# A change to a kernel

A Trainium2 kernel in raw Bass. Each change is traced through the code before it is run; then its result is given, and at the end why.

## The inputs

From the reference program:

~~~python
kernel_name = 'mk_seq_postln_d1_jaxref_r8_6f9bcb'
~~~

The reference program's inputs, by name, type and shape:

~~~text
L0_attn_x: float32 [4, 512, 256]
L0_attn_A_log: float32 [256, 16]
L0_attn_D: float32 [256]
L0_attn_W_x: float32 [96, 256]
L0_attn_W_dt: float32 [256, 64]
L0_attn_b_dt: float32 [256]
L0_ffn_router_w: float32 [256, 8]
L0_ffn_w1: float32 [8, 256, 1024]
L0_ffn_w2: float32 [8, 512, 256]
L0_ffn_w_gate: float32 [256, 1024]
L0_ffn_w_up: float32 [256, 1024]
L0_ffn_w_down: float32 [1024, 256]
~~~

## The kernel

This version passes the check below. Parts that the changes do not touch are left out, as marked.

~~~python
from contextlib import ExitStack
import numpy as np
import concourse.bass as bass
from concourse import mybir
P = 128
NB = 4
L = 512
T = NB * L
D = 256
DT = D // P
NS = 16
GC = P // NS
NG = D // GC
NQ = NG // 4
R = 64
XR = R + 2 * NS
TT = L // P
E = 8
INTER = 512
SI = 1024
NI = SI // P
NBLK = (2 * T) // P + E - 1
REGION = T + P
NLIST = E * REGION + P
ROW = D + 2
TRASH = T
EPS = 1e-5
# ... lines 28 to 31 left out
ACT = mybir.ActivationFunctionType
ALU = mybir.AluOpType
AX = mybir.AxisListType.X
ds = bass.ds
PREP = ["dp", "z0", "z1", "B", "C"]
FIRST_QUAD = ["x0", "x1", "x2", "x3"]
RING = 3
TURN = ["turn0", "turn1"]
GATES = [f"{w}{i}" for i in range(NI) for w in "gu"]
BANK = {"down0": 0, "dp": 1, "z0": 2, "z1": 1, "down1": 0, "turn0": 2, "turn1": 1, "back0": 1, "back1": 2,
        "logits": 0, "C": 1, "x0": 0, "x1": 2, "x2": 0, "x3": 2, "tokens": 1, "ranks": 0}
BANK |= {"logits": 1, "C": 2} | {f"g{i}": 2 - i % 2 for i in range(NI)} | {f"u{i}": 0 for i in range(NI)}
NWORK = 7
NRAW = 4
LATE = ["down0.1", "down0.2", "down0.3", "down0", "down1"] + [f"down1.{k}" for k in range(4)]
TENSOR_AT = {0: ["dp"], 1: ["z0"], 2: ["z1"], 4: ["turn0", "turn1"], 5: ["down0.1", "down0.2"], 6: ["down0.3"],
             7: ["down1.0"], 8: ["down1.1"], 9: ["back0", "back1"], 10: ["down1.2"], 11: ["logits", "down1.3"],
             12: ["g0"], 13: ["tokens", "u0"], 14: ["g1"], 15: ["u1"], 16: ["g2"], 17: ["u2"], 18: ["ranks", "g3"],
             19: ["u3"], 20: ["g4"], 21: ["u4"], 22: ["g5"], 23: ["u5"], 24: ["g6"], 25: ["u6"], 26: ["g7"],
             27: ["u7"], 28: ["C"], 29: ["B"], 30: ["down0.0"]}
SCALAR_AT = {3: ["dp"], 4: ["z0"], 5: ["z1"], 7: ["soft"], 9: ["turn0", "turn1"], 12: ["back0", "back1"], 13: ["log"],
             14: ["logits"], 15: ["g0"], 16: ["twin"], 17: ["g1"], 19: ["g2"], 20: ["ex"], 21: ["g3"], 23: ["g4"],
             25: ["g5"], 27: ["g6"], 29: ["g7"], 31: ["C"]}
VECTOR_AT = {5: ["turn0", "turn1"], 9: ["down0"], 11: ["back0", "back1"], 13: ["down1"], 15: ["tokens", "first"],
             16: ["u0", "second"], 17: ["v0"], 18: ["u1"], 19: ["v1"], 20: ["u2", "ranks"], 21: ["ex", "rows", "v2"],
             22: ["u3"], 23: ["v3"], 24: ["u4"], 25: ["v4"], 26: ["u5"], 27: ["v5"], 28: ["u6"], 29: ["v6"],
             30: ["u7"], 31: ["v7"]}
POOL_AT = {6: ["rstd"], 15: ["delta"], 17: ["dx"], 19: ["tok"], 22: ["score", "rows", "scatter0"],
           23: ["scatter1"], 24: ["scatter2"], 25: ["scatter3"], 26: ["scatter4"], 27: ["scatter5"], 28: ["scatter6"],
           29: ["scatter7"]}
TENSOR_0 = {9: ["dp.0"], 10: ["dp.1"], 13: ["z0"], 14: ["z1"], 23: ["C"], 29: ["B"]}
SCALAR_0 = {12: ["dp"], 15: ["z0"], 16: ["z1"], 17: ["soft"], 20: ["log"], 26: ["C"]}
POOL_0 = {21: ["delta"], 23: ["dx"]}
SHARED_ACT = {18: 0, 21: 1, 24: 2, 27: 3}
SHARED_POOL = {(0, 25): 0, (0, 28): 1, (1, 1): 2, (1, 3): 3}
LAST_QUAD_AT = 2
Y1_AT, Y0_AT = 4, 23
RT_STEPS = 18
PREP_STEPS = PREP + ["dp.0", "dp.1", "soft", "log", "delta", "dx"]
def side_steps(tables, b, n):
    for name in tables[min(b, 1)].get(n, ()):
        m = b + (1 if name in PREP_STEPS else -2 if name in LATE else -1)
        if 0 <= m < NB:
            yield m, name
LAST, REST = NB - 1, NB - 2
AFTER = ([(REST, "down0.1"), (LAST, "quad"), (REST, "down0.2"), (REST, "down0.3"), (LAST, "turn0"), (LAST, "turn1")]
         + [(REST, f"down1.{k}") for k in range(3)]
         + [(LAST, "back0"), (LAST, "back1"), (REST, "down1.3"), (LAST, "logits"), (LAST, "g0"), (LAST, "tokens"),
            (LAST, "u0"), (LAST, "g1"), (LAST, "u1"), (LAST, "ranks")]
         + [(LAST, n) for n in GATES[4:]]
         + [(LAST, f"down{i}.{k}") for i in range(2) for k in range(4)])
def count_uses():
    held, uses = [0] * NWORK, {}
    def use(m, name, k):
        held[k] += 1
        uses[m, name] = (k, held[k])
# ... lines 88 to 90 left out
    for b in range(NB):
        for n in range(NG):
            for m, name in side_steps((TENSOR_0, TENSOR_AT), b, n):
                name, _, piece = name.partition(".")
                if piece in ("", "0") and name in BANK:
                    use(m, name, BANK[name])
    k = 1
    for m, name in AFTER:
        name, _, piece = name.partition(".")
        if name != "quad" and piece in ("", "0"):
            use(m, name, k)
            k = (k + 1) % NWORK
    return uses, held
USES, HELD = count_uses()
SCAN_ACT, SETUP_ACT, SCAN_DVE = 3, 7, 6
PACK = [("wp", DT * XR), ("bcsel", 2 * P), ("bdt", DT), ("dpar", DT), ("alog", NG), ("ysel", 4 * 32),
        ("ident", P), ("rw", DT * E), ("rev", E), ("region", E), ("expert", E), ("block", NBLK)]
COL = {}
for _name, _n in PACK:
    COL[_name] = (sum(n for _, n in COL.values()) if COL else 0, _n)
NPACK = sum(n for _, n in PACK)
def program(nc, A, out):
    acc_d = nc.dram_tensor("acc_rows", [T + P, D], F32).ap()
    dd_d = nc.dram_tensor("delta_rows", [NB, 2, DT, 4, GC, 4, L], F32).ap()
    slot_d = nc.dram_tensor("slots", [NLIST, ROW], F32).ap()
    with ExitStack() as ctx:
        top = [(nc.sbuf_base + 63) // 64 * 64]
        def at(name, shape, dt=F32, offset=None):
            size = int(np.prod(shape[1:])) * (2 if dt == BF16 else 4)
            if offset is None:
                offset = top[0]
                top[0] += (size + 31) // 32 * 32
            return nc.alloc_sbuf_tensor_at(name, shape, dt, offset=offset)
        def sem(name):
            return ctx.enter_context(nc.semaphore(name))
        pk = at("pack", [P, NPACK])
        def col(name, rows=P):
            o, n = COL[name]
            return pk[0:rows, o:o + n]
        ident = col("ident")
        rev, region = col("rev"), col("region")
# ... lines 132 to 174 left out
        th = at("th", [P, 2, L])
        sums = at("sums", [P, 2, L])
        act_offset = top[0]
        act = at("act", [P, NI, L])
        wg_hi = at("wg_hi", [P, 2, DT, SI], F32R)
        wg_lo = at("wg_lo", [P, 2, DT, SI], F32R)
        lower_raw = at("lower_raw", [P, 2, P], F32, th_offset)
        wg_raw = at("wg_raw", [P, 2, DT, SI], F32, act_offset)
        epoch = top[0]
        KB = 1024
        wide = [[at(f"wide_delta{k}", [P, 4, L], F32, epoch + 8 * k * KB) for k in range(RING)],
                [at(f"wide_dx{k}", [P, 4, L], F32, epoch + o * KB) for k, o in enumerate((32, 48, 64))]]
        h = at("h", [P, 4, L], F32, epoch + 24 * KB)
        rel = at("rel", [P, DT, L], F32, epoch + 56 * KB)
        lnt = at("lnt", [P, DT, L], F32, epoch + 60 * KB)
        rel_0 = at("rel_0", [P, DT, L], F32, epoch + 8 * KB)
        sel = at("sel", [P, 4, P], F32, epoch + 12 * KB)
        sel_r = at("sel_r", [P, 4, P], F32R, th_offset + KB)
        bb = at("bb", [P, L], F32, epoch + 14 * KB)
        hc = at("hc", [P, 8, L], F32, epoch + 72 * KB)
        xT = at("xT", [P, DT, T], F32, epoch + 88 * KB)
        cc = at("cc", [P, 2, L], F32, epoch + 104 * KB)
        top[0] = epoch + 112 * KB
        dps = at("dps", [XR, L])
        aneg = at("aneg", [P, NG])
        dp1 = at("dp1", [P, DT])
        diag = at("diag", [P, DT, P], F32, epoch + 108 * KB)
        end_scan = top[0]
        assert end_scan <= nc.sbuf_usable_end, (end_scan, nc.sbuf_usable_end)
        w1_bytes = 2 * DT * 2 * INTER * 4
        w1_offset = epoch - E // 2 * w1_bytes
        assert w1_offset == th_offset - NI * D * 4
        w1 = at("w1", [P, E, 2, DT, 2 * INTER], F32R, w1_offset)
        w2 = at("w2", [P, E, INTER // P, D], F32, epoch + 64 * KB)
        w1_raw = at("w1_raw", [P, NRAW, 2 * INTER], F32, epoch + 96 * KB)
        sg = at("sg", [P, 2, INTER], F32, epoch + 96 * KB)
        ab = at("ab", [P, 2, INTER], F32, epoch + 100 * KB)
        xb = at("xb", [P, 4, D], F32, rT_offset)
        xbT = at("xbT", [P, 2, 2, DT, P], F32R, rT_offset + 4 * KB)
        aT = at("aT", [P, 2, INTER], F32, rT_offset + 8 * KB)
        ob = at("ob", [P, 2, D], F32, xe_offset)
        top[0] = w1_offset
# ... lines 217 to 225 left out
        bank = [ctx.enter_context(nc.psum_tensor(f"bank{k}", [P, L], F32)) for k in range(8)]
        da, b_p, yp, work = bank[0:3], bank[3], bank[4], bank[5:8]
        shared_banks = [*work, *da, b_p]
        gate_p, up_p = [bank[0], bank[2]], [bank[1], bank[3]]
        xt_p, at_p, out_p = bank[4], bank[5], bank[6:8]
# ... lines 231 to 244 left out
        z_log = sem("z_log")
        delta_ready = sem("delta_ready")
        dx_ready = sem("dx_ready")
        kept = [sem("delta_kept"), sem("dx_kept")]
        wide_in = [[sem(f"wide_{w}_in{k}") for k in range(RING)] for w in ("delta", "dx")]
        first = {n: sem(f"first_{n}") for n in ("exp", "log", "delta", "dx")}
        first_kept = sem("first_dx_kept")
        expanded = sem("expanded")
        first_hi = sem("first_hi")
        first_lo = sem("first_lo")
        b_ready = sem("b_ready")
        wg_ready = sem("wg_ready")
        den_ready = sem("den_ready")
        score_ready = sem("score_ready")
        posf_ready = sem("posf_ready")
        bb_ready = sem("bb_ready")
        decay_ready = sem("decay_ready")
        bx_ready = sem("bx_ready")
        scanned = sem("scanned")
        hc_ready = sem("hc_ready")
        y_quads = sem("y_quads")
        y_taken = sem("y_taken")
        stats = sem("stats")
        bn_step = sem("bn_step")
        rs_step = sem("rs_step")
        rstd_ready = sem("rstd_ready")
        xhi_ready = sem("xhi_ready")
        picked = sem("picked")
        ex_ready = sem("ex_ready")
        rt_step = sem("rt_step")
        ent_ready = sem("ent_ready")
        scattered = sem("scattered")
        th_ready = sem("th_ready")
        sums_out = sem("sums_out")
        info_ready = sem("info_ready")
        pads_ready = sem("pads_ready")
        raw_in = [sem(f"raw_in{k}") for k in range(NRAW)]
# ... lines 282 to 308 left out
        def xn_of(k):
            return xe[:, k, :, 0:D]
        def rel_of(m):
            return rel if m else rel_0
        def score_of(k):
            return xe[:, k, :, D + 1:D + 2].squeeze(2)
        def filled(eng, m, name):
            k, u = USES[m, name]
            eng.wait_ge(full[k], u)
            return shared_banks[k]
        def drain_of(eng, m, name):
            k, u = USES[m, name]
            eng.wait_ge(drained[k], u)
        def drained_by(instr, m, name):
            instr.then_inc(drained[USES[m, name][0]], 1)
        def wide_is_in(eng, what, k):
            eng.wait_ge(wide_in[what][k % RING], 64 * ((k - (NQ, 1)[what]) // RING + 1))
        def kept_with(m):
            return 64 * DT * m, 64 * (1 + DT * m)
        def alone(eng):
            eng.sem_inc(passed, 1)
        def blocks(eng, step):
            rounds = (NBLK - 5) // 4 - 1
            for c in range(4):
                step(0, c)
            for i in range(rounds):
                for c in range(4, 8):
                    step(i, c)
            for c in range(4 * rounds + 4, NBLK):
                step(0, c)
        @block.tensor
        def _(pe):
            def fill(m, name):
                k, u = USES[m, name]
                if u > 1:
                    pe.wait_ge(drained[k], u - 1)
                elif k == 6:
                    pe.wait_ge(bx_ready, NG * NB)
                elif k >= 3:
                    pe.wait_ge(scanned, NG * NB)
                return shared_banks[k]
            def filled_by(mm, m, name):
                mm.then_inc(full[USES[m, name][0]], 1)
            def prep(m, name):
                name, _, piece = name.partition(".")
                if name == "dp":
                    pe.wait_ge(x_in, 16 * (m + 1))
                    w = shared_banks[USES[m, name][0]] if piece == "1" else fill(m, name)
                    for k in (int(piece),) if piece else range(DT):
                        mm = nc.tensor.matmul(w[0:XR, :], col("wp")[:, k * XR:(k + 1) * XR],
                                              xT[:, k, m * L:(m + 1) * L], start=(k == 0), stop=(k == DT - 1))
                elif name in ("z0", "z1"):
                    w = fill(m, name)
                    dt = int(name[1])
                    if dt == 0:
                        drain_of(pe, m, "dp")
                    mm = nc.tensor.matmul(w[:, :], col("bcsel")[0:R, dt * P:(dt + 1) * P], dps[0:R, :], start=True, stop=True)
                elif name == "B":
                    drain_of(pe, m, "dp")
                    if m > 0:
                        pe.wait_ge(bx_ready, NG * m)
                    nc.tensor.matmul(b_p[:, :], col("bcsel")[R:XR, 0:P], dps[R:XR, :], start=True,
                                     stop=True).then_inc(b_ready, 1)
                    return
                else:
                    w = fill(m, name)
                    mm = nc.tensor.matmul(w[:, :], col("bcsel")[R:XR, P:2 * P], dps[R:XR, :], start=True, stop=True)
                if piece != "0":
                    filled_by(mm, m, name)
            def sum_quad(b, k):
                pe.wait_ge(hc_ready, NG * b + 4 * k + 4)
                if b + k == 0:
                    pe.wait_ge(dconst, 4)
                if k % 4 == 0 and b + k > 0:
                    pe.wait_ge(y_taken, DT * b + k // 4)
                if k % 4 == 0:
                    nc.tensor.matmul(yp[:, :], diag[:, k // 4, :], xT[:, k // 4, b * L:(b + 1) * L], start=True,
                                     stop=False)
                for q in range(4):
# ... lines 388 to 390 left out
            def post(m, name):
# ... lines 392 to 431 left out
                elif name[0] in "gu":
                    i, side = int(name[1:]), "gu".index(name[0])
                    if m == 0 and name == "g0":
                        pe.wait_ge(wg_ready, 2 * DT)
                    w = fill(m, name)
# ... lines 437 to 454 left out
            def spread(dst, n, parts):
                dt, k, q = n // 16, n // 4 % 4, n % 4
                r = slice(32 * q, 32 * q + 32)
                for t, (which, rows) in enumerate(parts):
                    mm = nc.tensor.matmul(dst[:, :], which[r, k, :], rows[r, dt, :], start=(t == 0),
                                          stop=(t == len(parts) - 1))
                return mm
            def expand(n):
                if n == 0:
                    pe.wait_ge(first["delta"], 1)
                elif n == 4 or n == 16:
                    pe.wait_ge(first_lo, n // 16 + 1)
                if n >= 3:
                    pe.wait_ge(scanned, n - 2)
                parts = [(sel, rel_0)] if n < 4 else [(sel_r, xhi), (sel_r, xlo)]
                spread(da[n % 3], n, parts).then_inc(expanded, 1)
# ... lines 471 to 497 left out
            def turn_rows(i):
                pe.wait_ge(rows_in[i % 4], 16 * (i // 4 + 1))
                if i >= 1:
                    pe.wait_ge(xbT_ready, i)
                for dt in range(DT):
                    mm = nc.tensor.transpose(xt_p[:, dt * P:(dt + 1) * P], xb[:, i % 4, dt * P:(dt + 1) * P], ident)
                mm.then_inc(xt_full, 1)
# ... lines 505 to 522 left out
            def turn_act(i):
                pe.wait_ge(ab_ready, i + 1)
                if i >= 1:
                    pe.wait_ge(aT_ready, i)
                for k in range(INTER // P):
                    mm = nc.tensor.transpose(at_p[:, k * P:(k + 1) * P], ab[:, i % 2, k * P:(k + 1) * P], ident)
                mm.then_inc(at_full, 1)
            def down(i):
                expert = pe.value_load(info[0:1, 0, i:i + 1], min_val=0, max_val=E - 1)
                base = pe.snap(expert * (INTER // P * D))
                pe.wait_ge(aT_ready, i + 1)
                if i >= 2:
                    pe.wait_ge(ob_ready, i - 1)
                for k in range(INTER // P):
                    mm = nc.tensor.matmul(out_p[i % 2][:, 0:D], aT[:, i % 2, k * P:(k + 1) * P],
                                          w2_flat[:, ds(base + k * D, D)], start=(k == 0), stop=(k == INTER // P - 1))
                mm.then_inc(out_full, 1)
# ... lines 540 to 560 left out
        def _(se):
            act_ = nc.scalar.activation
            def prep(m, name):
# ... lines 564 to 577 left out
                elif name == "soft":
                    drain_of(se, m, "z1")
                    act_(lnt[:, :, :], lnt[:, :, :], ACT.Exp, scale=-1.0).then_inc(z_exp, 1)
                elif name == "log":
                    se.wait_ge(z_exp, m + 1)
                    act_(lnt[:, :, :], lnt[:, :, :], ACT.Ln, bias=1.0).then_inc(z_log, 1)
                else:
                    w = filled(se, m, name)
                    if m >= 2:
                        se.wait_ge(hc_ready, NG * (m - 1))
                    drained_by(act_(cc[:, m % 2, :], w[:, :], ACT.Copy), m, name)
            def post(m, name):
                if name in ("turn0", "turn1"):
                    i = int(name[4])
                    se.wait_ge(rstd_ready, m + 1)
                    if m > 0:
                        se.wait_ge(scattered, 128 * m)
                    w = filled(se, m, name)
                    for t in range(2):
                        a = act_(xe[:, 0, 2 * i + t, 0:D], w[:, t * D:(t + 1) * D], ACT.Identity,
                                 bias=nbias[:, 2 * i + t:2 * i + t + 1], scale=rstd[:, 2 * i + t:2 * i + t + 1])
                    drained_by(a, m, name)
                elif name == "twin":
                    drain_of(se, m, "turn1")
                    if m > 0:
                        if m == LAST:
                            se.wait_ge(sums_out, 16 * NB)
                        else:
                            drain_of(se, m - 1, "down1")
                    act_(xn_of(1), xn_of(0), ACT.Copy).then_inc(twin_ready, 1)
                elif name in ("back0", "back1"):
                    dt = int(name[4])
                    w = filled(se, m, name)
                    act_(xhi[:, dt, :], w[:, :], ACT.Copy).then_inc(xhi_ready, 1)
                elif name == "logits":
                    w = filled(se, m, name)
                    drained_by(act_(lgt[:, :], w[0:2 * E, :], ACT.Copy), m, name)
                elif name == "ex":
                    se.wait_ge(picked, m + 1)
                    act_(ex[:, :], gap[:, :], ACT.Exp).then_inc(ex_ready, 1)
                else:
                    i = int(name[1:])
                    w = filled(se, m, name)
                    if i >= 2:
                        drain_of(se, m, f"u{i - 2}")
                    elif m > 0:
                        drain_of(se, m - 1, f"u{i + NI - 2}")
                    act_(th[:, i % 2, :], w[:, :], ACT.Tanh, scale=0.5).then_inc(th_ready, 1)
            def take_y(b, dt):
                se.wait_ge(y_quads, NQ * b + 4 * dt + 4)
                act_(rT[:, dt, :], yp[:, :], ACT.Copy).then_inc(y_taken, 1)
            se.wait_ge(packed, 16)
            act_(aneg[:, :], col("alog"), ACT.Exp).then_inc(const_ready, 1)
            act_(rw[:, :, 0, :], col("rw").rearrange("p (k e) -> p k e", e=E), ACT.Copy).then_inc(const_ready, 1)
            se.wait_ge(lower_in, 16)
            act_(lower[:, :, :], lower_raw[:, :, :], ACT.Copy).then_inc(const_ready, 1)
            for name in ("dp", "z0", "z1"):
                prep(0, name)
            drain_of(se, 0, "z1")
            for dt in range(DT):
                act_(lnt[:, dt, :], lnt[:, dt, :], ACT.Exp, scale=-1.0).then_inc((first["exp"], z_exp)[dt], 1)
            for dt in range(DT):
                se.wait_ge((first["exp"], z_exp)[dt], 1)
                act_(lnt[:, dt, :], lnt[:, dt, :], ACT.Ln, bias=1.0).then_inc((first["log"], z_log)[dt], 1)
            se.wait_ge(b_ready, 1)
            act_(bb[:, :], b_p[:, :], ACT.Copy).then_inc(bb_ready, 1)
            act_(ex[:, :], col("alog")[:, 0:TT], ACT.Exp)
            se.wait_ge(dconst, SCAN_DVE)
            for b in range(NB):
                for n in range(NG):
                    k, q = (NG * b + n) // 4, n % 4
                    decay = da[(NG * b + n) % 3][:, :]
                    if b == 0:
                        se.wait_ge(expanded, n + 1)
                        delta = decay
                    else:
                        wide_is_in(se, 0, k)
                        se.wait_ge(scanned, NG * b + n - 2)
                        delta = wide[0][k % RING][:, q, :]
                    act_(decay, delta, ACT.Exp, scale=aneg[:, n:n + 1]).then_inc(decay_ready, 1)
                    if b + n == 0:
                        prep(0, "C")
                        act_(sel_r[:, :, :], sel[:, :, :], ACT.Copy).then_inc(first_hi, 1)
                    if b == 0 and n < DT:
                        se.wait_ge((first["delta"], delta_ready)[n], 1)
                        act_(xhi[:, n, :], rel_0[:, n, :], ACT.Copy).then_inc(first_hi, 1)
                    if n == Y1_AT and b > 0:
                        take_y(b - 1, 1)
                    if n == Y0_AT:
                        take_y(b, 0)
                    for m, name in side_steps((SCALAR_0, SCALAR_AT), b, n):
                        (prep if name in PREP_STEPS else post)(m, name)
                    if b == 0 and n in SHARED_ACT:
                        side, k = divmod(SHARED_ACT[n], DT)
                        se.wait_ge(shared_in, 16)
                        act_(wg_hi[:, side, k, :], wg_raw[:, side, k, :], ACT.Copy).then_inc(const_ready, 1)
            def split(j):
                e, k = divmod(j, DT)
                if e < E // 2:
                    se.wait_ge(early_in[e], 16)
                    if e < 2:
                        se.wait_ge(scanned, NG * NB)
                    else:
                        se.wait_ge(decay_ready, NG * NB)
                    raw = w1[:, E - 1 - e, 1, k, :].bitcast(F32)
                else:
                    se.wait_ge(raw_in[(j - E) % NRAW], 16 * ((j - E) // NRAW + 1))
                    filled(se, LAST, "u7" if e < 6 else "down1")
                    raw = w1_raw[:, (j - E) % NRAW, :]
                act_(w1[:, E - 1 - e, 0, k, :], raw, ACT.Copy).then_inc(hi_split, 1)
            for j in range(4):
                split(j)
# ... lines 690 to 701 left out
            def rows(i):
                se.wait_ge(xt_full, i + 1)
                if i >= 2:
                    se.wait_ge(up_full, i - 1)
                act_(xbT[:, i % 2, 0, :, :].rearrange("p k t -> p (k t)"), xt_p[:, 0:D],
                     ACT.Copy).then_inc(xb_hi_ready, 1)
            def silu(i):
                se.wait_ge(gate_full, i + 1)
                if i >= 2:
                    se.wait_ge(ab_ready, i - 1)
                else:
                    se.wait_ge(lo_split, E + NRAW + 1)
                act_(sg[:, i % 2, :], gate_p[i % 2][:, :], ACT.Silu).then_inc(sg_ready, 1)
            def scale(i):
                se.wait_ge(out_full, i + 1)
                se.wait_ge(list_in[i % 8], 16 * (i // 8 + 1))
                if i >= 2:
                    se.wait_ge(added, 16 * (i - 1))
                if i == 0:
                    se.wait_ge(sums_out, 16 * (NB + 1))
                act_(ob[:, i % 2, :], out_p[i % 2][:, 0:D], ACT.Copy,
                     scale=lst[:, i % 8, 1:2]).then_inc(ob_ready, 1)
            rows(0)
# ... lines 725 to 731 left out
                if i + 1 < NBLK:
                    silu(i + 1)
                if i >= 1:
                    scale(i - 1)
            scale(NBLK - 1)
            for b in range(NB - 1):
                se.wait_ge(fin_rstd, b + 1)
                for t in range(TT):
                    j = b * TT + t
                    a = act_(fin_o[:, b, t, :], fin[:, b, t, :], ACT.Identity,
                             bias=fin_nb[:, j:j + 1], scale=fin_rs[:, j:j + 1])
                a.then_inc(fin_ready, 1)
        @block.vector
        def _(ve_):
            tt = nc.vector.tensor_tensor
            chain = {"k": 0}
            def drive(k):
                b = k // NQ
                ve_.wait_ge(b_ready, b + 1)
                wide_is_in(ve_, 1, k)
                at_ = wide[1][k % RING]
                wide_b = b_p[:, :].unsqueeze(1).to_broadcast([P, 4, L])
                tt(out=at_[:, :, :], in0=at_[:, :, :], in1=wide_b, op=ALU.mult).then_inc(bx_ready, 8 if k == 1 else 4)
            def drive_first(q):
                ve_.wait_ge(bb_ready, 1)
                w = filled(ve_, 0, f"x{q}")
                drained_by(tt(out=wide[1][0][:, q, :], in0=w[:, :], in1=bb[:, :], op=ALU.mult), 0, f"x{q}")
            def scan(b, n):
                ve_.wait_ge(decay_ready, NG * b + n + 1)
                if NG * b + n < 4:
                    drain_of(ve_, 0, f"x{n}")
                else:
                    ve_.wait_ge(bx_ready, NG * b + n + 1)
                if NG * b + n >= 4:
                    ve_.wait_ge(hc_ready, NG * b + n - 3)
                nc.vector.tensor_tensor_scan(out=h[:, n % 4, :], data0=da[(NG * b + n) % 3][:, :],
                                             data1=wide[1][(NG * b + n) // 4 % RING][:, n % 4, :],
                                             initial=0.0, op0=ALU.mult, op1=ALU.add).then_inc(scanned, 1)
            def post(m, name):
                def link(instr):
                    chain["k"] += 1
                    instr.then_inc(rt_step, 1)
                    ve_.wait_ge(rt_step, RT_STEPS * m + chain["k"])
                def per_token(ap):
                    return ap.unsqueeze(2).to_broadcast([P, TT, E])
                def per_expert(ap):
                    return ap.unsqueeze(1).to_broadcast([P, TT, E])
                if name in ("turn0", "turn1"):
                    i = int(name[4])
                    w = filled(ve_, m, name)
                    for t in range(2):
# ... lines 783 to 799 left out
                elif name in ("first", "second"):
                    k = 1 if name == "second" else 0
                    src = (lg, lg2)[k]
                    if k == 0:
                        drain_of(ve_, m, "tokens")
                    link(nc.vector.tensor_reduce(out=mx[:, k, :], in_=src[:, :, :], axis=AX, op=ALU.max))
                    link(tt(out=eq[:, k], in0=src[:, :, :], in1=per_token(mx[:, k, :]), op=ALU.is_equal))
                    link(tt(out=key[:, k], in0=eq[:, k], in1=per_expert(rev), op=ALU.mult))
                    link(nc.vector.tensor_reduce(out=kk[:, k, :], in_=key[:, k], axis=AX, op=ALU.max))
                    link(tt(out=oh[:, k], in0=per_expert(rev), in1=per_token(kk[:, k, :]), op=ALU.is_equal))
                    if k == 0:
                        link(nc.vector.scalar_tensor_tensor(
                            out=lg2[:, :, :], in0=oh[:, 0], scalar=-3e38, in1=lg[:, :, :],
                            op0=ALU.mult, op1=ALU.add))
                    else:
                        link(tt(out=gap[:, :], in0=mx[:, 1, :], in1=mx[:, 0, :], op=ALU.subtract))
# ... lines 816 to 831 left out
                elif name == "rows":
                    rank = rk[:, :, :].unsqueeze(1).to_broadcast([P, 2, TT, E])
                    link(tt(out=pr[:, :, :, :], in0=oh[:, :, :, :], in1=rank, op=ALU.mult))
                    assert chain["k"] == RT_STEPS, chain
                    if m > 0:
# ... lines 837 to 839 left out
                elif name[0] == "u":
# ... lines 841 to 843 left out
                    drained_by(nc.vector.scalar_tensor_tensor(out=act[:, i, :], in0=th[:, i % 2, :], scalar=1.0,
                                                              in1=w[:, :], op0=ALU.add, op1=ALU.mult), m, name)
                elif name[0] == "v":
                    i = int(name[1:])
                    drain_of(ve_, m, f"u{i}")
                    w = filled(ve_, m, f"g{i}")
                    drained_by(nc.vector.scalar_tensor_tensor(out=act[:, i, :], in0=w[:, :], scalar=0.5,
                                                              in1=act[:, i, :], op0=ALU.mult, op1=ALU.mult),
                               m, f"g{i}")
                else:
# ... lines 854 to 871 left out
            s.then_inc(dconst, 1)
            ve_.wait_ge(const_ready, 2)
            nc.vector.tensor_scalar_mul(aneg[:, :], aneg[:, :], -1.0).then_inc(dconst, 1)
            tt(out=rw[:, :, 1, :], in0=col("rw").rearrange("p (k e) -> p k e", e=E),
               in1=rw[:, :, 0, :].bitcast(F32), op=ALU.subtract).then_inc(dconst, 1)
            ve_.wait_ge(x_in, 16)
            for dt in range(DT):
                ve_.wait_ge((first["log"], z_log)[dt], 1)
                tt(out=rel_0[:, dt, :], in0=rel_0[:, dt, :], in1=lnt[:, dt, :],
                   op=ALU.add).then_inc((first["delta"], delta_ready)[dt], 1)
                ve_.wait_ge((first["delta"], delta_ready)[dt], 1)
                tt(out=lnt[:, dt, :], in0=rel_0[:, dt, :], in1=xT[:, dt, 0:L],
                   op=ALU.mult).then_inc((first["dx"], dx_ready)[dt], 1)
            ve_.wait_ge(dconst, SCAN_DVE)
            for b in range(NB):
                for n in range(NG):
                    if b == 0 and n < 4:
                        drive_first(n)
                    elif n % 4 == 0:
                        drive((NG * b + n) // 4)
                    scan(b, n)
                    for m, name in side_steps(({}, VECTOR_AT), b, n):
                        post(m, name)
            def split(j):
                e, k = divmod(j, DT)
                ve_.wait_ge(hi_split, j + 1)
                at_ = w1[:, E - 1 - e, :, k, :]
                raw = at_[:, 1, :].bitcast(F32) if e < E // 2 else w1_raw[:, (j - E) % NRAW, :]
                tt(out=at_[:, 1, :], in0=raw, in1=at_[:, 0, :].bitcast(F32), op=ALU.subtract).then_inc(lo_split, 1)
            split(0)
            split(1)
            post(LAST, "turn0")
            post(LAST, "turn1")
            post(REST, "down0")
            ve_.wait_ge(rstd_ready, NB)
            for j in range(2, 4):
                split(j)
# ... lines 909 to 916 left out
            def info_link(instr):
                blk["k"] += 1
                instr.then_inc(info_step, 1)
                ve_.wait_ge(info_step, blk["k"])
            def by_expert(ap):
                return ap.unsqueeze(1).to_broadcast([1, NBLK, E])
            def by_block(ap):
                return ap.unsqueeze(2).to_broadcast([1, NBLK, E])
            nc.vector.tensor_copy(pads[:, :], offs[0:1, NB * TT, :]).then_inc(pads_ready, 1)
            number, expert = col("block", 1), col("expert", 1)
# ... lines 927 to 931 left out
            info_link(nc.vector.tensor_tensor_scan(out=cnt[:, 2, :], data0=cnt[:, 1, :], data1=cnt[:, 0, :],
                                                   initial=0.0, op0=ALU.mult, op1=ALU.add))
            info_link(tt(out=cnt[:, 3, :], in0=cnt[:, 2, :], in1=cnt[:, 0, :], op=ALU.subtract))
            info_link(tt(out=btw[:, :, :], in0=by_block(number), in1=by_expert(cnt[:, 2, :]), op=ALU.is_ge))
# ... lines 936 to 938 left out
            info_link(nc.vector.tensor_scalar(out=btc[:, 2, :], in0=btc[:, 0, :], scalar1=float(E - 1), scalar2=None,
                                              op0=ALU.min))
            info_link(tt(out=btw[:, :, :], in0=by_expert(expert), in1=by_block(btc[:, 2, :]), op=ALU.is_equal))
            info_link(tt(out=btw[:, :, :], in0=btw[:, :, :], in1=by_expert(cnt[:, 3, :]), op=ALU.mult))
            info_link(nc.vector.tensor_reduce(out=btc[:, 3, :], in_=btw[:, :, :], axis=AX, op=ALU.add))
            info_link(tt(out=btc[:, 4, :], in0=number, in1=btc[:, 3, :], op=ALU.subtract))
            info_link(nc.vector.tensor_scalar(out=btc[:, 5, :], in0=btc[:, 4, :], scalar1=float(P),
                                              scalar2=-float(E * REGION), op0=ALU.mult, op1=ALU.add))
            info_link(nc.vector.scalar_tensor_tensor(out=btc[:, 6, :], in0=btc[:, 2, :], scalar=float(REGION),
                                                     in1=btc[:, 5, :], op0=ALU.mult, op1=ALU.add))
            info_link(tt(out=btc[:, 7, :], in0=btc[:, 6, :], in1=btc[:, 1, :], op=ALU.mult))
            info_link(nc.vector.tensor_copy(info[:, 0, :], btc[:, 2, :]))
            nc.vector.tensor_scalar_add(info[:, 1, :], btc[:, 7, :], float(E * REGION)).then_inc(info_ready, 1)
# ... lines 952 to 957 left out
            def rows_lo(i):
                ve_.wait_ge(xb_hi_ready, i + 1)
                at_ = xbT[:, i % 2, :, :, :].rearrange("p s k t -> p s (k t)")
                tt(out=at_[:, 1, :], in0=xt_p[:, 0:D], in1=at_[:, 0, :].bitcast(F32),
                   op=ALU.subtract).then_inc(xbT_ready, 1)
            def gated(i):
                ve_.wait_ge(sg_ready, i + 1)
                ve_.wait_ge(up_full, i + 1)
                if i >= 2:
                    ve_.wait_ge(at_full, i - 1)
                else:
                    ve_.wait_ge(lo_split, E + NRAW + 2)
                tt(out=ab[:, i % 2, :], in0=up_p[i % 2][:, :], in1=sg[:, i % 2, :], op=ALU.mult).then_inc(ab_ready, 1)
            def turned(i):
                ve_.wait_ge(at_full, i + 1)
                if i >= 2:
                    ve_.wait_ge(out_full, i - 1)
                nc.vector.tensor_copy(aT[:, i % 2, :], at_p[:, :]).then_inc(aT_ready, 1)
# ... lines 976 to 1004 left out
        def _(po):
            def rstd_of(lo_, hi_, done, k, buffers):
                r = slice(lo_, hi_)
                mv, ve, mhalf, rstd, nbias = buffers
                var, mean = mv[:, r, 1:2].squeeze(2), mv[:, r, 0:1].squeeze(2)
                alone(po)
                po.tensor_scalar(out=ve[:, r], in0=var, scalar1=EPS, scalar2=None, op0=ALU.add).then_inc(rs_step, 1)
                own = 1 if mv is fin_mv else 0
                po.wait_ge(rs_step, 2 * k + 1 + own)
                po.tensor_tensor(out=rstd[:, r], in0=ve[:, r], in1=mhalf[:, r], op=ALU.pow)
                po.tensor_scalar(out=nbias[:, r], in0=mean, scalar1=-1.0, scalar2=None,
                                 op0=ALU.mult).then_inc(rs_step, 1)
                po.wait_ge(rs_step, 2 * k + 2 + own)
                alone(po)
                po.tensor_tensor(out=nbias[:, r], in0=nbias[:, r], in1=rstd[:, r], op=ALU.mult).then_inc(done, 1)
            def post(m, name):
                if name == "rstd":
                    po.wait_ge(stats, 2 * (m + 1))
                    if m > 0:
                        drain_of(po, m - 1, "turn1")
                    rstd_of(0, TT, rstd_ready, m, (mv, ve, mhalf, rstd, nbias))
                elif name == "tok":
                    if m > 0:
                        po.wait_ge(scattered, 128 * m)
                    po.tensor_copy(xe[:, :, :, D:D + 1].squeeze(3).bitcast(I32),
                                   tok[:, m, :].unsqueeze(1).to_broadcast([P, 2, TT])).then_inc(tok_ready, 1)
                elif name == "delta":
                    po.wait_ge(z_log, m + 1)
                    po.tensor_tensor(out=rel[:, :, :], in0=rel[:, :, :], in1=lnt[:, :, :],
                                     op=ALU.add).then_inc(delta_ready, 1)
                elif name == "dx":
                    po.wait_ge(delta_ready, m + 1)
                    po.wait_ge(x_in, 16 * (m + 1))
                    alone(po)
                    po.tensor_tensor(out=lnt[:, :, :], in0=rel[:, :, :], in1=xT[:, :, m * L:(m + 1) * L],
                                     op=ALU.mult).then_inc(dx_ready, 1)
                elif name == "score":
                    po.wait_ge(den_ready, m + 1)
                    if m > 0:
                        po.wait_ge(scattered, 128 * m)
                    alone(po)
                    po.tensor_tensor(out=score_of(1), in0=ex[:, :], in1=score_of(0),
                                     op=ALU.mult).then_inc(score_ready, 1)
                elif name == "rows":
                    po.wait_ge(posf_ready, m + 1)
                    po.tensor_copy(pos[:, m, :, :], posf[:, :, :]).then_inc(ent_ready, 1)
                else:
                    k, t = divmod(int(name[7:]), TT)
                    if k + t == 0:
                        po.wait_ge(tok_ready, m + 1)
                        po.wait_ge(den_ready, m + 1)
                    if k == 1:
                        po.wait_ge(score_ready, m + 1)
                        po.wait_ge(twin_ready, m + 1)
                    po.wait_ge(ent_ready, m + 1)
                    alone(po)
                    po.indirect_dma_start(out=slot_d, in_=xe[:, k, t, :], in_offset=None,
                                          out_offset=bass.IndirectOffsetOnAxis(ap=pos[:, m, k, t:t + 1], axis=0)
                                          ).then_inc(scattered, 16)
# ... lines 1064 to 1068 left out
            for b in range(NB):
                if b == 1:
                    po.wait_ge(tok_in, 16)
                for n in range(NG):
                    po.wait_ge(scanned, NG * b + n + 1)
                    if n == 0:
                        drain_of(po, b, "C")
                    if NG * b + n >= 8:
                        po.wait_ge(y_quads, NQ * b + (n - 8) // 4 + 1)
                    alone(po)
                    po.tensor_tensor(out=hc[:, n % 8, :], in0=h[:, n % 4, :], in1=cc[:, b % 2, :],
                                     op=ALU.mult).then_inc(hc_ready, 1)
                    if (b, n) in SHARED_POOL:
                        j = SHARED_POOL[b, n]
                        side, k = divmod(j, DT)
                        po.wait_ge(const_ready, SCAN_ACT + j + 1)
                        alone(po)
                        po.tensor_tensor(out=wg_lo[:, side, k, :], in0=wg_raw[:, side, k, :],
                                         in1=wg_hi[:, side, k, :].bitcast(F32), op=ALU.subtract).then_inc(wg_ready, 1)
                    for m, name in side_steps((POOL_0, POOL_AT), b, n):
                        post(m, name)
            for name in ("rstd", "tok", "score", "rows"):
                post(LAST, name)
            for j in range(2 * TT):
                post(LAST, f"scatter{j}")
            def add(i):
                po.wait_ge(ob_ready, i + 1)
                if i >= 1:
                    po.wait_ge(added, 16 * i)
                alone(po)
                po.indirect_dma_start(out=acc_d, in_=ob[:, i % 2, :], in_offset=None, compute_op=ALU.add,
                                      out_offset=bass.IndirectOffsetOnAxis(ap=lst[:, i % 8, 0:1].bitcast(I32), axis=0)
                                      ).then_inc(added, 16)
            po.wait_ge(sums_out, 16 * (NB + 1))
            for i in range(NBLK - 1):
                add(i)
            add(NBLK - 1)
            po.memset(fin_half[:, :], -0.5).then_inc(rs_step, 1)
# ... lines 1107 to 1110 left out
        def _(sp):
# ... lines 1112 to 1116 left out
            def rows_to(m, what, dt, done):
                for q in range(4):
                    sp.dma_start(dd_d[m, what, dt].rearrange("k c q l -> q (k c) l")[q],
                                 (rel, lnt)[what][32 * q:32 * q + 32, dt, :]).then_inc(done, 16)
            def keep(m, what):
                sp.wait_ge((delta_ready, dx_ready)[what], m + 1)
                for dt in range(DT):
                    rows_to(m, what, dt, kept[what])
            def load_wide(k, what):
                b, c = divmod(k, NQ)
                if b == 0 and c < 4:
                    sp.wait_ge(first_kept, 64)
                else:
                    sp.wait_ge(kept[what], kept_with(b)[what])
                if what == 1 and k >= RING:
                    sp.wait_ge(scanned, 4 * (k - RING + 1))
                if what == 0 and k >= NQ + RING - 1:
                    sp.wait_ge(decay_ready, 4 * (k - RING + 1))
                rows = dd_d[b, what, c // 4, c % 4].rearrange("c q l -> c (q l)")
                for j in range(4):
                    sp.dma_start(wide[what][k % RING][j::4, :, :].rearrange("p q l -> p (q l)"),
                                 rows[j::4, :].unsqueeze(0).to_broadcast([NS, 2, 4 * L])
                                 ).then_inc(wide_in[what][k % RING], 16)
            def rows_of(table, m):
                return table[m * L:(m + 1) * L, :].rearrange("(t p) d -> p t d", p=P)
            def store(m):
                src = sums[:, :, :].rearrange("p i (t d) -> p (i t) d", d=D) if m < REST else xn_of(1)
                drain_of(sp, m, "down1")
                alone(sp)
                sp.dma_start(rows_of(acc_d, m), src).then_inc(sums_out, 16)
            sp.wait_ge(first["dx"], 1)
# ... lines 1148 to 1152 left out
            def load_x(b):
                sp.wait_ge(x_in, 16 * b)
                sp.dma_start(xT[:, :, b * L:(b + 1) * L], A["xT"][:, :, b * L:(b + 1) * L]).then_inc(x_in, 16)
            load_x(1)
            def load_early(e):
                sp.dma_start(w1[:, E - 1 - e, 1, :, :].bitcast(F32), A["w1"][:, e, :, :]).then_inc(early_in[e], 16)
            def load_piece(j):
                if j >= E + NRAW:
                    sp.wait_ge(lo_split, j - NRAW + 1)
                sp.dma_start(w1_raw[:, (j - E) % NRAW, :],
                             A["w1"][:, j // DT, j % DT, :]).then_inc(raw_in[(j - E) % NRAW], 16)
            def load_w2(lo_, hi_):
                sp.dma_start(w2[:, lo_:hi_, :, :], A["w2"][:, lo_:hi_, :, :]).then_inc(w2_in, 16)
            for k in range(RING, NQ * NB):
                b, c = divmod(k, NQ)
                if b > 0:
# ... lines 1169 to 1199 left out
            load_w2(6, 8)
            sp.wait_ge(y_quads, NQ * NB)
            load_w2(2, 6)
            store(REST)
            def pad(e):
                row = sp.value_load(pads[0:1, e:e + 1], min_val=0, max_val=E * REGION - P)
                sp.dma_start(slot_d[ds(row, P), :], A["empty"]).then_inc(padded, 16)
# ... lines 1207 to 1209 left out
            def list_row(i):
                return sp.value_load(info[0:1, 1, i:i + 1], min_val=0, max_val=NLIST - P)
            def fetch(i):
                row = list_row(i)
                if i >= 4:
                    sp.wait_ge(xt_full, i - 3)
                if i >= 8:
                    sp.wait_ge(added, 16 * (i - 7))
                alone(sp)
                sp.dma_start(xb[:, i % 4, :], slot_d[ds(row, P), 0:D]).then_inc(rows_in[i % 4], 16)
                sp.dma_start(lst[:, i % 8, :], slot_d[ds(row, P), D:ROW]).then_inc(list_in[i % 8], 16)
# ... lines 1221 to 1242 left out
def kernel(**inputs):
# ... lines 1244 to 1247 left out
    def tiles(a):
        return np.ascontiguousarray(a.reshape(-1, P, a.shape[-1]).transpose(1, 0, 2))
# ... lines 1250 to 1270 left out
    for name, v in (("rev", E - np.arange(E)), ("region", REGION * np.arange(E)), ("expert", np.arange(E)),
                    ("block", np.arange(NBLK))):
        parts[name] = np.tile(v.astype(np.float32), (P, 1))
# ... lines 1274 to 1294 left out
    args = {n: nc.dram_tensor(f"in_{n}", a.shape, mybir.dt.from_np(a.dtype), kind="ExternalInput").ap()
            for n, a in arrays.items()}
    out = nc.dram_tensor("out", (T, D), F32, kind="ExternalOutput").ap()
# ... lines 1298 to 1301 left out
~~~

## The check

Each version is built for the chip and then run in the instruction-level simulator with its race detector on. The run must end, and the outputs must be finite and agree with the reference within bounds. A version can fail by a data race, a semaphore race, a deadlock, NaN or inf, wrong values, a read of memory that it has not written, or a refusal by the build. The simulator fills memory that was never written with NaN and refuses most reads of bytes that still belong to an earlier tile. The race detector takes semaphore waits and drains, with what follows from them, as order. Queue order serves between TensorE's matmuls and transposes, except in the row-tile case below; on another engine it does not order a compute instruction's write after an earlier compute instruction's read, whatever the distance. It also counts as data races, when nothing orders them, two engines on one PSUM bank and 32-partition quadrant, reads included; two matmuls from different row tiles of one tiling mode into one bank and quadrant; and two Pool instructions in which different Q7 cores both read or both write the same 16 partitions, the cores being counted from each operand's start partition. A wait on an engine's compute instruction covers its earlier compute instructions. Most reads of SBUF or PSUM bytes last written under another tensor's name are refused, padding included.

## Change 1, to the kernel above

~~~diff
--- before.py
+++ after.py
@@ -65,6 +65,7 @@
 SHARED_ACT = {18: 0, 21: 1, 24: 2, 27: 3}
 SHARED_POOL = {(0, 25): 0, (0, 28): 1, (1, 1): 2, (1, 3): 3}
 LAST_QUAD_AT = 2
+POOL_QUAD, POOL_QUAD_AT = 3, 8
 Y1_AT, Y0_AT = 4, 23
 RT_STEPS = 18
 PREP_STEPS = PREP + ["dp.0", "dp.1", "soft", "log", "delta", "dx"]
@@ -190,7 +191,7 @@
         rel_0 = at("rel_0", [P, DT, L], F32, epoch + 8 * KB)
         sel = at("sel", [P, 4, P], F32, epoch + 12 * KB)
         sel_r = at("sel_r", [P, 4, P], F32R, th_offset + KB)
-        bb = at("bb", [P, L], F32, epoch + 14 * KB)
+        bb = at("bb", [P, L], F32, epoch + 109 * KB)
         hc = at("hc", [P, 8, L], F32, epoch + 72 * KB)
         xT = at("xT", [P, DT, T], F32, epoch + 88 * KB)
         cc = at("cc", [P, 2, L], F32, epoch + 104 * KB)
@@ -260,6 +261,7 @@
         bb_ready = sem("bb_ready")
         decay_ready = sem("decay_ready")
         bx_ready = sem("bx_ready")
+        pool_bx = sem("pool_bx")
         scanned = sem("scanned")
         hc_ready = sem("hc_ready")
         y_quads = sem("y_quads")
@@ -325,6 +327,9 @@
             eng.wait_ge(wide_in[what][k % RING], 64 * ((k - (NQ, 1)[what]) // RING + 1))
         def kept_with(m):
             return 64 * DT * m, 64 * (1 + DT * m)
+        def products(g):
+            b, n = divmod(g, NG)
+            return (NG - 4) * b + n - min(max(n - 4 * POOL_QUAD, 0), 4)
         def alone(eng):
             eng.sem_inc(passed, 1)
         def blocks(eng, step):
@@ -343,7 +348,7 @@
                 if u > 1:
                     pe.wait_ge(drained[k], u - 1)
                 elif k == 6:
-                    pe.wait_ge(bx_ready, NG * NB)
+                    pe.wait_ge(bx_ready, products(NG * NB))
                 elif k >= 3:
                     pe.wait_ge(scanned, NG * NB)
                 return shared_banks[k]
@@ -366,7 +371,8 @@
                 elif name == "B":
                     drain_of(pe, m, "dp")
                     if m > 0:
-                        pe.wait_ge(bx_ready, NG * m)
+                        pe.wait_ge(bx_ready, products(NG * m))
+                        pe.wait_ge(bb_ready, m)
                     nc.tensor.matmul(b_p[:, :], col("bcsel")[R:XR, 0:P], dps[R:XR, :], start=True,
                                      stop=True).then_inc(b_ready, 1)
                     return
@@ -661,6 +667,10 @@
                     if b == 0 and n < DT:
                         se.wait_ge((first["delta"], delta_ready)[n], 1)
                         act_(xhi[:, n, :], rel_0[:, n, :], ACT.Copy).then_inc(first_hi, 1)
+                    if n == 0 and b > 0:
+                        se.wait_ge(b_ready, b + 1)
+                        se.wait_ge(pool_bx, 4 * b)
+                        act_(bb[:, :], b_p[:, :], ACT.Copy).then_inc(bb_ready, 1)
                     if n == Y1_AT and b > 0:
                         take_y(b - 1, 1)
                     if n == Y0_AT:
@@ -747,7 +757,7 @@
             chain = {"k": 0}
             def drive(k):
                 b = k // NQ
-                ve_.wait_ge(b_ready, b + 1)
+                ve_.wait_ge(bb_ready, b + 1)
                 wide_is_in(ve_, 1, k)
                 at_ = wide[1][k % RING]
                 wide_b = b_p[:, :].unsqueeze(1).to_broadcast([P, 4, L])
@@ -761,7 +771,10 @@
                 if NG * b + n < 4:
                     drain_of(ve_, 0, f"x{n}")
                 else:
-                    ve_.wait_ge(bx_ready, NG * b + n + 1)
+                    if n // 4 == POOL_QUAD:
+                        ve_.wait_ge(pool_bx, 4 * b + n % 4 + 1)
+                    else:
+                        ve_.wait_ge(bx_ready, products(NG * b + n + 1))
                 if NG * b + n >= 4:
                     ve_.wait_ge(hc_ready, NG * b + n - 3)
                 nc.vector.tensor_tensor_scan(out=h[:, n % 4, :], data0=da[(NG * b + n) % 3][:, :],
@@ -887,7 +900,7 @@
                 for n in range(NG):
                     if b == 0 and n < 4:
                         drive_first(n)
-                    elif n % 4 == 0:
+                    elif n % 4 == 0 and n // 4 != POOL_QUAD:
                         drive((NG * b + n) // 4)
                     scan(b, n)
                     for m, name in side_steps(({}, VECTOR_AT), b, n):
@@ -1085,6 +1098,15 @@
                         alone(po)
                         po.tensor_tensor(out=wg_lo[:, side, k, :], in0=wg_raw[:, side, k, :],
                                          in1=wg_hi[:, side, k, :].bitcast(F32), op=ALU.subtract).then_inc(wg_ready, 1)
+                    if POOL_QUAD_AT <= n < POOL_QUAD_AT + 4:
+                        k, q = NQ * b + POOL_QUAD, n - POOL_QUAD_AT
+                        if q == 0:
+                            wide_is_in(po, 1, k)
+                            po.wait_ge(bb_ready, b + 1)
+                        alone(po)
+                        at_ = wide[1][k % RING]
+                        po.tensor_tensor(out=at_[:, q, :], in0=at_[:, q, :], in1=bb[:, :],
+                                         op=ALU.mult).then_inc(pool_bx, 1)
                     for m, name in side_steps((POOL_0, POOL_AT), b, n):
                         post(m, name)
             for name in ("rstd", "tok", "score", "rows"):
~~~

### Trace

1. Hunks in order.
   - Constants: `POOL_QUAD, POOL_QUAD_AT = 3, 8`.
   - `bb` moves from `epoch + 14 * KB` to `epoch + 109 * KB`.
   - New semaphore `pool_bx`.
   - New helper `products(g)`.
   - `fill` for bank index 6 waits `bx_ready` at `products(NG * NB)`.
   - PE `B` waits `bx_ready` at `products(NG * m)`, plus `bb_ready` at m.
   - ACT copies `b_p` to `bb` at n == 0 of blocks 1 to 3.
   - `drive` waits `bb_ready` in place of `b_ready`.
   - `scan` waits `pool_bx` for quad 3 and `products` otherwise.
   - DVE skips `drive` for quad 3.
   - Pool multiplies `wide[1]` by `bb` at n = 8 to 11.

2. Space for `bb`. `cc` takes 2\*512\*4 = 4 KiB, 104 to 108. `diag` takes 2\*128\*4 = 1 KiB, 108 to 109. `bb` takes 2 KiB, 109 to 111. `dps` starts at 112 because `top[0] = epoch + 112 * KB`. No live scan tensor is hit, and `end_scan` does not grow. In the old place `bb` shared bytes with `wide_delta1` (8 to 16), where it could not have survived past block 0, so the move is needed.

3. Does a later tensor hit the new place while `bb` lives? `w1_raw` covers 96 to 112, and its slot 3 (108 to 112) lies over `diag` and `bb`. `sg` and `ab` end at 104; `w2` covers 64 to 96. The SP lines that issue the first `load_piece` are left out (1169 to 1199). Slot 3 already has to follow the last read of `diag`, which is PE's k = 4 of block 3, behind `pe.wait_ge(hc_ready, NG * b + 4 * k + 4)` = 116, that is, hc of n = 19. The last Pool read of `bb` is at n = 11 of block 3, earlier on Pool, and a wait on an engine's compute instruction covers its earlier compute instructions. Any wait that protects `diag` therefore also protects `bb`.

4. Counts of `bx_ready`. `drive_first` adds none. In block 0, k=1 adds 8, k=2 adds 4, k=3 is skipped, k=4 to 7 add 16: 28. Later blocks: 7 drives of 4 = 28. Total 112.
   - `products(32)`: b=1, n=0 gives 28. `products(128)` = 112. Both match exactly.
   - Scan b=0, n=4: `products(5)` = 5, total 0 before drive 1 and 8 after.
   - n=8: 9, total 8 before and 12 after. n=11: 12.
   - n=16: `products(17)` = 17 - 4 = 13, total 12 before and 16 after.
   - n=31: g=32 gives 28.
   - b=1, n=0: 29, total 28 before and 32 after. n=11: g=44 gives 40, total 28+12 = 40.
   - Block 3, n=31: 112.

   Each wait needs its own quad's drive and can be met.

5. Counts of `pool_bx`. Pool adds one per q, 4 per block. Scan n=12 of b=0 waits 1, n=15 waits 4; b=3, n=15 waits 16, the total. Each is the product in `wide[1][k % RING][:, q, :]` that this scan reads.

6. `wide_is_in(po, 1, k)` for k = 3, 11, 19, 27.
   - k=3, slot 0: 64\*(2//3+1) = 64, the first load there.
   - k=11, slot 2: 64\*4, loads 2, 5, 8, 11.
   - k=19, slot 1: 64\*7, loads 1, 4, ..., 19.
   - k=27, slot 0: 64\*9, loads 3, ..., 27.

   Could load k+3 add early? `sp.wait_ge(scanned, 4 * (k - RING + 1))` for k+3 needs all of quad k scanned, each scan behind `pool_bx`, each of those behind Pool's wait. No foreign increment can meet it, and that same chain orders Pool's in-place write before the next DMA write.

7. Is the load issued early enough for Pool at n=8? Load 8b+3 needs `scanned` >= 4\*(8b+1), i.e. n=3 of the block. Part of SP's order is left out. Pool's `delta` (n=15) or DVE's `down1` (n=13) could not precede this load, since DVE's old `drive` at n=12 needed it. On the printed waits Pool gets its data at n=8.

8. Cycle between Pool and DVE? Pool at n=8 needs `scanned` 32b+9, then hc 8, then product 0. Scan 12 needs `hc_ready` 32b+9 and product 0. Product 3 comes after hc 11, and scan 15 needs hc 11 anyway. Pool's wait for `y_quads` 8b+1 depends on hc 0 to 3 and on ACT's `take_y` at n=4, neither of which needs scan 12. No cycle forms.

9. Cycle through ACT at n == 0? It waits `b_ready` b+1 and `pool_bx` 4b. For b=1, `pool_bx` is 4 since n=11 of block 0. `B` for m=1 is traced at PE's n=29 and needs `bx_ready` 28 (drive 7, at DVE's n=28) and `bb_ready` 1. For m=3: 84, and `bb_ready` 3 from b=2, n=0. Just before it in PE order stands `C` (n=28, bank 2), waiting for the drain of `g6`, which is DVE's `v6` at n=29. None of these needs ACT in block b. ACT's exp before the copy waits `scanned` 32b-2, old work. DVE's `drive(8b)` then gets `bb_ready` b+1. It closes.

10. Does `b_p` (bank 3) collide? Reads by two engines count. ACT's copy is behind `b_ready`; each `drive` is behind `ve_.wait_ge(bb_ready, b + 1)`, after that copy. PE's rewrite has both `bx_ready` 28m (all drives) and `bb_ready` m (ACT's read). AFTER's use of index 6 waits 112, and the last drives follow ACT's fourth copy. Pool reads `bb` in SBUF, never the bank, as the Trainium skill's PSUM page requires.

11. `bb` reuse. RAW: Pool waits `bb_ready` b+1 at q=0, which covers q=1 to 3. WAR against Pool: `se.wait_ge(pool_bx, 4 * b)`. WAR against DVE's `drive_first`: exp at b=1, n=0 has waited `scanned` 30, after those reads. Only ACT increments `bb_ready` (1, 2, 3, 4); only Pool increments `pool_bx`.

12. Pool neighbours. All operands start at partition 0, so core k stays on its own 16 partitions. hc touches `h`, `cc`, `hc`; the product touches `wide[1]`, `bb`. Nothing is shared between consecutive instructions. The operands are fp32 in SBUF, legal for Pool. DVE's scan of quad 2 and its drive of quad 4 use other slots: for b=0, quads 2, 3, 4 sit in slots 2, 0, 1.

13. Left out, and not judged: the rest of `prep`, `post`, `sum_quad`, `count_uses`, and SP's load order. The printed uses of `bx_ready` are all converted. Arithmetic is the same fp32 product with the same `B` values. The riskiest new access is ACT's rewrite of `bb` beside Pool's reads, closed by `se.wait_ge(pool_bx, 4 * b)`; next is bank 3 with a second reader, closed by `bb_ready` in both `drive` and `B`. The forecast is that the version passes.

Verdict before the run: it passes the check (chance of passing: 88 in 100).

### Result

The version passed the check. It also gave the right result on a Trainium2 chip.

## Why change 1 passed

A near version failed with a data race:

~~~text
PsumBankConflict: PSUM bank conflict (core 0): DVE READ(bank3) and the earlier Activation READ(bank3) both use PSUM bank 3, partitions 0-31, and nothing orders them: the earlier instruction is Activation instruction #65 and engine DVE is only synchronized with Activation instructions through #63.
Prior Instruction I-6439 : ACT Activation wait:S[pool_bx]>=4 out=[dt.float32@bb_107_set:[[512, 128], [1, 512]]] in=[dt.float32@bank3_set:[[512, 128], [1, 512]], 0, 1, 0] func=ActivationFunctionType.Copy  update:S[bb_ready]++1
[cut]
~~~

From that version to this one:

~~~diff
--- before.py
+++ after.py
@@ -758,5 +758,5 @@
             def drive(k):
                 b = k // NQ
-                ve_.wait_ge(b_ready, b + 1)
+                ve_.wait_ge(bb_ready, b + 1)
                 wide_is_in(ve_, 1, k)
                 at_ = wide[1][k % RING]
~~~

The easiest place to break is PSUM bank 3. Before the change ACT read `b_p` only once, in block 0, and DVE's `drive_first` waited for `bb_ready` 1 ahead of every `drive`, so `b_ready` was enough for `drive`. The change adds an ACT read of `b_p` at n == 0 of blocks 1 to 3, while `drive` reads the same bank on DVE. Both readers depend on PE's `B` matmul, and `b_ready` does not order them against each other. The line that does is `ve_.wait_ge(bb_ready, b + 1)`.

The near version keeps `b_ready` there. Its message names `I-6439`, the ACT Copy from `bank3` with `pool_bx` >= 4, which is the block 1 copy, against a DVE read of `bank3`, likely `drive(8)`. DVE was ordered only through ACT's #63, and the copy is #65.

The deciding rule is the check's: two engines on one bank and quadrant conflict, reads included. The PSUM page says the same of the chip for accesses at the same time, where such reads raise `PSUM_COLLISION` and mostly return wrong data. The near version on a chip is not run.

PE's rewrite is held by `bx_ready` at `products(NG * m)` and `bb_ready` at m. ACT's rewrite of `bb` is held by `pool_bx` at 4b.

The trace in hindsight. The forecast was right. Step 10 decided it: it named ACT's copy and `drive` as readers of bank 3 and closed the pair with `bb_ready`, the line the near version lacks. The recount agrees: 28 `bx_ready` per block and 112 in all, 16 `pool_bx`, `wide_in` values of 64 times 1, 4, 7 and 9, and `bb_ready` ending at 4.

Step 3 inferred the protection of `w1_raw` slot 3 from `diag`, and step 7 inferred SP's load order; both rest on left-out lines. Step 7 excluded SP waits from n=13 on, but not waits on work between Pool's n=8 and DVE's n=12. The clean run settles both doubts for this version.

To carry over. When a change gives a PSUM bank a second reading engine, check that the two readers are ordered with each other, not only each with the matmul that fills the bank, and that the next fill waits for both.
